# A change to a kernel

A Trainium2 kernel in raw Bass for eight cores. Each change is traced through the code before it is run; then its result is given, and at the end why.

## The inputs

From the reference program:

~~~python
kernel_name = 'mk_seq_postln_d1_jaxref_1024_a810b8'
def setup_inputs(seed: int = 0):
    np.random.seed(seed)
    _w = jnp.asarray
    def _L0_attn_setup():
        import jax, jax.numpy as jnp
        import numpy as np
        D_MODEL = 1024
        NUM_HEADS = 16
        B, S = (1, 4096)
        key = jax.random.key(seed)
        kx, kq, kk, kv, ko = jax.random.split(key, 5)
        std = (1.0 / D_MODEL) ** 0.5
        def trunc(k):
            return std * jax.random.truncated_normal(k, -3.0, 3.0, (D_MODEL, D_MODEL), dtype=jnp.float32)
        return {'x': jax.random.normal(kx, (B, S, D_MODEL), dtype=jnp.float32), 'W_Q': trunc(kq), 'W_K': trunc(kk), 'W_V': trunc(kv), 'W_O': trunc(ko)}
    _L0_attn_in = _L0_attn_setup()
    def _L0_ffn_setup():
        import jax, jax.numpy as jnp
        import numpy as np
        DIM = 1024
        HID = 2816
        E = 8
        TOP_K = 2
        EPS = 1e-06
        def _rmsnorm(x, w):
            var = jnp.mean(jnp.square(x), axis=-1, keepdims=True)
            return x * jax.lax.rsqrt(var + EPS) * w
        key = jax.random.key(seed)
        ks = jax.random.split(key, 5)
        x = jax.random.normal(ks[0], (4, 2048, DIM), dtype=jnp.float32)
        norm_weight = jnp.ones((DIM,), dtype=jnp.float32)
        router_weight = jax.random.normal(ks[1], (E, DIM), dtype=jnp.float32) * 0.02
        gate_up_weight = jax.random.normal(ks[2], (E, 2 * HID, DIM), dtype=jnp.float32) * (0.02 / np.sqrt(E))
        down_weight = jax.random.normal(ks[3], (E, DIM, HID), dtype=jnp.float32) * (0.02 / np.sqrt(E))
        residual_alpha = jnp.float32(1.0)
        return {'x': x, 'norm_weight': norm_weight, 'router_weight': router_weight, 'gate_up_weight': gate_up_weight, 'down_weight': down_weight, 'residual_alpha': residual_alpha}
    _L0_ffn_in = _L0_ffn_setup()
    _d = {
        "L0_attn_x": _L0_attn_in["x"],
        "L0_attn_W_Q": _L0_attn_in["W_Q"],
        "L0_attn_W_K": _L0_attn_in["W_K"],
        "L0_attn_W_V": _L0_attn_in["W_V"],
        "L0_attn_W_O": _L0_attn_in["W_O"],
        "L0_ffn_norm_weight": _L0_ffn_in["norm_weight"],
        "L0_ffn_router_weight": _L0_ffn_in["router_weight"],
        "L0_ffn_gate_up_weight": _L0_ffn_in["gate_up_weight"],
        "L0_ffn_down_weight": _L0_ffn_in["down_weight"],
        "L0_ffn_residual_alpha": _L0_ffn_in["residual_alpha"],
    }
    _x0 = _d["L0_attn_x"]
    _d["L0_attn_x"] = jax.random.normal(jax.random.fold_in(jax.random.key(seed), 1), (4, 4096, 1024), dtype=_x0.dtype)
    del _x0
    return _d
~~~

## The kernel

This version passes the check below. Parts that the changes do not touch are left out, as marked.

~~~python
import numpy as np
import concourse.bass as bass
import concourse.mybir as mybir
from concourse.bass_utils import run_bass_kernel_spmd
F32 = mybir.dt.float32
BF16 = mybir.dt.bfloat16
I32 = mybir.dt.int32
AF = mybir.ActivationFunctionType
ALU = mybir.AluOpType
AX = mybir.AxisListType
D = 1024
S = 4096
B = 4
HID = 2816
E = 8
TOK = 2048
HC = HID // 128
NT = TOK // 128
def steps_of(s):
    full = [[(c, 0, 512, 0)] for c in range(8 * s + 1)] + [[(8 * s + 4, 0, 512, 0)]]
    return full + [[(8 * s + 1, 128, 384, 0)], [(8 * s + 5, 128, 384, 0)],
                   [(8 * s + 2, 256, 256, 0), (8 * s + 6, 256, 256, 256)],
                   [(8 * s + 3, 384, 128, 0), (8 * s + 7, 384, 128, 128)]]
STEPS = [(s, k, p) for s in range(4) for k, p in enumerate(steps_of(s))]
NST = len(STEPS)
S0 = [sum(len(steps_of(x)) for x in range(s)) for s in range(5)]
NPAIR = 8
SHIFT = 36.0
LAST_ROW = {False: ("R", 7), True: ("R", 11)}
UNITS_AT = {
    (0, 4): [("K", 0)],
    (1, 4): [("K", 1)], (1, 6): [("K", 2)], (1, 8): [("K", 3)], (1, 10): [("K", 4)], (1, 12): [("K", 5)],
    (2, 4): [("K", 6)], (2, 5): [("R", 0)], (2, 6): [("K", 7)], (2, 7): [("R", 1)], (2, 8): [("Q", 0)], (2, 9): [("R", 2)],
    (2, 10): [("Q", 1)], (2, 11): [("R", 3)], (2, 12): [("Q", 2)], (2, 13): [("R", 4)], (2, 14): [("Q", 3)], (2, 15): [("R", 5)],
    (2, 16): [("V", 0)], (2, 17): [("R", 6)], (2, 18): [("R", 7)], (2, 19): [("V", 1)], (2, 21): [("V", 2)],
    (3, 4): [("R", 8)], (3, 5): [("V", 3)], (3, 6): [("R", 9)], (3, 8): [("R", 10)], (3, 9): [("V", 4)], (3, 10): [("R", 11)],
    (3, 13): [("V", 5)], (3, 14): [("B", 0)], (3, 17): [("V", 6)], (3, 21): [("V", 7)],
}
LN_STEPS = {1: (7, 9, 11, 13), 2: (8, 12, 16, 20), 3: (8, 12, 16, 20)}
WO_STEPS = {1: (4, 5, 6, 7, 8, 9, 10, 11), 2: (4, 6, 8, 10, 12, 14, 16, 18), 3: (4, 6, 8, 10, 12, 14, 16, 18)}
TR_STEPS = {5: 0, 7: 1, 9: 2, 11: 3, 13: 4, 15: 5, 17: 6, 19: 7}
LG_STEPS = {9: 0, 13: 1, 17: 2, 20: 3}
TAIL = [("W", 0, 24), ("T", 0, 16), ("W", 0, 25), ("T", 0, 17), ("W", 0, 26), ("W", 0, 27), ("L", 0, 8), ("T", 0, 18), ("N", 0, 12),
        ("T", 0, 19), ("W", 0, 28), ("W", 0, 29), ("L", 0, 9), ("T", 0, 20), ("N", 0, 13), ("T", 0, 21), ("W", 0, 30), ("W", 0, 31),
        ("L", 0, 10), ("T", 0, 22), ("N", 0, 14), ("T", 0, 23), ("T", 0, 24), ("L", 0, 11), ("T", 0, 25), ("N", 0, 15)] + [
            ("T", 0, 26), ("L", 0, 12), ("T", 0, 27), ("T", 0, 28), ("L", 0, 13), ("T", 0, 29), ("T", 0, 30), ("L", 0, 14), ("T", 0, 31), ("L", 0, 15)]
def units_at(j, s, k):
    if j < NPAIR - 1:
        return [(u, j + 1, 8 * (j % 2) + i if u == "V" else i) for u, i in UNITS_AT.get((s, k), [])
                if u != "V" or j < NPAIR - 2]
    out = []
    if s > 0 and k in WO_STEPS[s]:
        out.append(("W", 0, 8 * (s - 1) + WO_STEPS[s].index(k)))
    if s > 1 and k in TR_STEPS:
        out.append(("T", 0, 8 * (s - 2) + TR_STEPS[k]))
    if s > 1 and k in LG_STEPS:
        out.append(("L", 0, 4 * (s - 2) + LG_STEPS[k]))
    return out
def first_units():
    out = []
    for hw in range(8):
        out.append(("K", 0, hw))
        if hw % 2 == 0:
            out.append(("Q", 0, hw // 2))
        out += [("V", 0, 2 * hw), ("V", 0, 2 * hw + 1), ("R", 0, hw)]
        if hw % 2 == 0:
            out.append(("R", 0, 8 + hw // 2))
    return out + [("B", 0, 0)]
UNO = {}
UEND = []
for u_ in first_units():
    UNO[u_] = len(UNO)
NFIRST = len(UNO)
for j_ in range(NPAIR):
    for s_, k_, _ in STEPS:
        for u_ in units_at(j_, s_, k_):
            UNO[u_] = len(UNO)
        if k_ == S0[s_ + 1] - S0[s_] - 1:
            UEND.append(len(UNO))
for u_ in TAIL:
    if u_[0] != "N":
        UNO[u_] = len(UNO)
NUNIT = len(UNO)
ROWS = [u for u in UNO if u[0] == "R"]
ROWNO = {u: i for i, u in enumerate(ROWS)}
def token_index(half):
    return np.concatenate([np.arange(128) + 128 * (8 * w + 2 * i + half) for w in range(4) for i in range(4)])
NBIG, NSML = 8, 7
ORDER = [0] + [t for i in range(NSML) for t in (i + 1, NBIG + i)]
TILES = [(512 * t, 512) if t < NBIG else (512 * NBIG + 256 * (t - NBIG), 256) for t in ORDER]
SLOTS = 512 * NBIG + 256 * NSML
ROWS0 = [sum(n // 128 for _, n in TILES[:i]) for i in range(len(TILES) + 1)]
RG = 18
RW = 28
NEV = 3
TURN_AT = [6, 10, 14, 18]
STG = [hc for hc in range(HC) if hc not in (1, 5, 9, 13, 16, 20)]
NSTG = len(STG)
C_IOTA, C_TIE, C_THR, C_HC, C_LOW, C_ID2 = 0, 8, 16, 32, 54, 118
NCST = 120
def build_nc():
    nc = bass.Bass("TRN2", target_bir_lowering=False)
    xw = nc.dram_tensor("xw", [8 * 128, 8 * 512], F32, kind="ExternalInput").ap()
    xo = nc.dram_tensor("xo", [TOK, D], F32, kind="ExternalInput").ap()
    wqk = nc.dram_tensor("wqk", [8 * 128, 2 * D], F32, kind="ExternalInput").ap()
    wv = nc.dram_tensor("wv", [4 * 128, 8 * 256], F32, kind="ExternalInput").ap()
    wo = nc.dram_tensor("wo", [128, 8 * D], F32, kind="ExternalInput").ap()
    am = nc.dram_tensor("am", [128, 256], F32, kind="ExternalInput").ap()
    rtt = nc.dram_tensor("rtt", [128, 8 * E], F32, kind="ExternalInput").ap()
    nwt = nc.dram_tensor("nwt", [128, 8], F32, kind="ExternalInput").ap()
    idn = nc.dram_tensor("idn", [128, 128], F32, kind="ExternalInput").ap()
    blk = nc.dram_tensor("blk", [128, 2], F32, kind="ExternalInput").ap()
    nwb = nc.dram_tensor("nwb", [128, D], F32, kind="ExternalInput").ap()
    alb = nc.dram_tensor("alb", [128, 1], F32, kind="ExternalInput").ap()
    wgu = nc.dram_tensor("wgu", [E * HID, 2 * D], F32, kind="ExternalInput").ap()
    wdn = nc.dram_tensor("wdn", [E * HID, D], F32, kind="ExternalInput").ap()
    cst = nc.dram_tensor("cst", [128, NCST], F32, kind="ExternalInput").ap()
    tri = nc.dram_tensor("tri", [128, 256], F32, kind="ExternalInput").ap()
    xres = nc.dram_tensor("xres", [TOK, D], F32, kind="Internal").ap()
    xs = nc.dram_tensor("xs", [SLOTS, D], BF16, kind="Internal").ap()
    wgub = nc.dram_tensor("wgub", [E * NSTG * 128, 2 * D], BF16, kind="Internal").ap()
    wdnb = nc.dram_tensor("wdnb", [E * NSTG * 128, D], BF16, kind="Internal").ap()
    ys = nc.dram_tensor("ys", [SLOTS, D], F32, kind="Internal").ap()
    out = nc.dram_tensor("out", [TOK, D], F32, kind="ExternalOutput").ap()
    cur = [(nc.sbuf_base + 63) // 64 * 64]
    def place(name, shape, dt):
        off = (cur[0] + 63) // 64 * 64
        cur[0] = off + int(np.prod(shape[1:])) * (2 if dt == BF16 else 4)
        assert cur[0] <= nc.sbuf_top, name
        return nc.alloc_sbuf_tensor_at(name, shape, dt, offset=off).ap()
    def place_at(name, shape, dt, off):
        assert off + int(np.prod(shape[1:])) * (2 if dt == BF16 else 4) <= nc.sbuf_top, name
        return nc.alloc_sbuf_tensor_at(name, shape, dt, offset=off).ap()
# ... lines 134 to 157 left out
    xsb = place("xsb", [128, 8 * 4096], BF16)
    y_sb = place("y_sb", [128, 8 * TOK], BF16)
    oK = (cur[0] + 63) // 64 * 64
    kT, qT, vv = [], [], []
    for i in range(2):
        kT.append(place(f"kT{i}", [128, S], BF16))
        qT.append(place(f"qT{i}", [128, TOK], BF16))
        vv.append(place(f"vv{i}", [128, 32 * 384], BF16))
    pt = [place(f"pt{i}", [128, 1024], BF16) for i in range(3)]
    oW = (cur[0] + 63) // 64 * 64
    wqkb = [place(f"wqkb{i}", [128, 2 * D], BF16) for i in range(2)]
    wvb = [place(f"wvb{i}", [128, 8 * 256], BF16) for i in range(2)]
    sq = [place(f"sq{i}", [128, 512], BF16) for i in range(2)]
    oL = (cur[0] + 63) // 64 * 64
    lnS = place("lnS", [128, 512], F32)
    rden = place("rden", [128, 512], F32)
    endA = cur[0]
    cur[0] = oY
    wob = place("wob", [128, 8 * D], BF16)
# ... lines 177 to 201 left out
    sc = [nc.alloc_psum_tensor(f"sc{i}", [128, 1024], F32).ap() for i in range(2)]
    pa = [nc.alloc_psum_tensor(f"pa{i}", [128, 1024], F32).ap() for i in range(2)]
    pb = [t[:, h * 512:(h + 1) * 512] for t in sc + pa for h in range(2)]
    turned = pb[7].bitcast(BF16)
    def vones(buf, c, hh):
        o = c * 384 + hh // 2 * 192 + hh % 2 * 64
        return vv[buf][:, o:o + 128]
    def sem(name):
        return nc.alloc_semaphore(name=name)
    l_x = [sem(f"l_x{i}") for i in range(8)]
    l_wqk = [sem(f"l_wqk{i}") for i in range(2)]
    l_wv = [sem(f"l_wv{i}") for i in range(2)]
# ... lines 214 to 237 left out
    p_u1 = sem("p_u1")
    p_qk = sem("p_qk")
    p_pv = sem("p_pv")
# ... lines 241 to 248 left out
    a_lnl = sem("a_lnl")
    a_rl = sem("a_rl")
# ... lines 251 to 257 left out
    v_const = sem("v_const")
    v_u1 = sem("v_u1")
    v_msk = sem("v_msk")
    v_dg = sem("v_dg")
    v_bm = sem("v_bm")
    v_bound = sem("v_bound")
    v_y = sem("v_y")
    v_z1 = sem("v_z1")
    v_var = sem("v_var")
    v_xh = sem("v_xh")
# ... lines 268 to 281 left out
    NQK = NPAIR * NST
    ST = [stat[:, i * NT:(i + 1) * NT] for i in range(10)]
    sA, sB, nmean, ssq, lnv, rstd, msq, lnm, r2s = ST[:9]
    def col(a, tt):
        return a[:, tt:tt + 1]
    def masked_no(n):
        j, i = n // NST, n % NST
        s, k, _ = STEPS[i]
        d = max(0, k - 8 * s + 1)
        return 32 * j + 8 * s + (0, 1, 2, 3, 4, 6, 8)[d]
    def unit_bank(slot, u):
        return pb[4 + 2 * ((slot + 1) % 2) + u % 2]
    def tensor_program(e):
        def unit(slot, key):
            kind, j, i = key
            u = UNO[key]
            o = unit_bank(slot, u)
            if u >= 2:
                e.wait_ge(v_u1, u - 1)
            if slot >= 1:
                e.wait_ge(v_y, 2 * slot)
            if kind == "K" or kind == "Q":
                hw = i if kind == "K" else 2 * i
                c0 = D if kind == "K" else 0
                e.wait_ge(l_wqk[j % 2], 16 * (j // 2 + 1))
                e.wait_ge(l_x[hw], 16)
                for dc in range(8):
                    m = e.matmul(o[:, :], wqkb[j % 2][:, c0 + dc * 128:c0 + (dc + 1) * 128],
                                 xsb[:, hw * 4096 + dc * 512:hw * 4096 + (dc + 1) * 512], start=(dc == 0), stop=(dc == 7))
            elif kind == "V":
                g = j // 2 if j == 0 else (j + 1) // 2
                e.wait_ge(l_wv[g % 2], 16 * (g // 2 + 1))
                e.wait_ge(l_x[i // 2], 16)
                for t in range(2):
                    x0 = i // 2 * 4096 + i % 2 * 256 + t * 128
                    for dc in range(8):
                        m = e.matmul(o[:, t * 256:(t + 1) * 256], xsb[:, x0 + dc * 512:x0 + dc * 512 + 128],
                                     wvb[g % 2][:, dc * 256:(dc + 1) * 256], start=(dc == 0), stop=(dc == 7))
            elif kind == "R":
                r = ROWNO[key]
                if r == 0:
                    e.wait_ge(l_blk, 16)
                e.wait_ge(g_sq, r + 1)
                m = e.matmul(o[0:2, :], blkb[:, :], sq[r % 2][:, :], start=True, stop=True)
            elif kind == "B":
                e.wait_ge(v_dg, j + 1)
                m = e.matmul(o[:, 0:2], ones2[:, :], kqm[:, 14:16], start=True, stop=True)
            elif kind == "T":
                tt, half = i // 2, i % 2
                if i == 0:
                    e.wait_ge(l_idn, 16)
                e.wait_ge(v_xh, tt + 1)
                for b in range(4):
                    m = e.transpose(o[:, b * 128:(b + 1) * 128],
                                    xh[tt % 8][:, half * 512 + b * 128:half * 512 + (b + 1) * 128], ident[:, :])
            elif kind == "L":
                e.wait_ge(v_u1, UNO[("T", 0, 2 * i + 1)] + 1)
                for dc in range(8):
                    m = e.matmul(o[:, 0:E], xhT[i % 2][:, dc * 128:(dc + 1) * 128], wrt[:, dc * E:(dc + 1) * E],
                                 start=(dc == 0), stop=(dc == 7))
            else:
                tt, half = i // 2, i % 2
                if i == 0:
                    e.wait_ge(l_wot, 16)
                if i % 8 == 0:
                    e.wait_ge(v_y, 2 * (4 * 7 + tt // 4 + 1))
                for ic in range(8):
                    m = e.matmul(o[:, :], y_sb[:, ic * TOK + tt * 128:ic * TOK + (tt + 1) * 128],
                                 wob[:, ic * D + half * 512:ic * D + half * 512 + 512], start=(ic == 0), stop=(ic == 7))
            m.then_inc(p_u1, 1)
        def scores(n):
            j, i = n // NST, n % NST
            s, k, parts = STEPS[i]
            if n >= 2:
                e.wait_ge(a_exp, n - 1)
            if i == 0:
                e.wait_ge(v_u1, max(UNO[("K", j, 7)], UNO[("Q", j, 3)]) + 1)
            for x, (c, q0, w, c0) in enumerate(parts):
                for hh in range(2):
                    m = e.matmul(sc[n % 2][:, hh * 512 + c0:hh * 512 + c0 + w],
                                 kT[j % 2][hh * 64:(hh + 1) * 64, c * 128:(c + 1) * 128],
                                 qT[j % 2][hh * 64:(hh + 1) * 64, s * 512 + q0:s * 512 + q0 + w], start=True, stop=True)
            m.then_inc(p_qk, 1)
        def values(n):
            j, i = n // NST, n % NST
            s, k, parts = STEPS[i]
            slot = 4 * j + s
            e.wait_ge(a_exp, n + 1)
            if k >= 8 * s:
                e.wait_ge(v_msk, masked_no(n))
            if k == 0:
                e.wait_ge(v_u1, UEND[slot - 1] if slot > 0 else NFIRST)
                if slot >= 2:
                    e.wait_ge(v_y, 2 * (slot - 1))
            last = i + 1 == S0[s + 1]
            for x, (c, q0, w, c0) in enumerate(parts):
                for hh in range(2):
                    m = e.matmul(pa[slot % 2][:, hh * 512 + q0:hh * 512 + 512], vones(j // 2 % 2, c, 2 * (j % 2) + hh),
                                 pt[n % 3][:, hh * 512 + c0:hh * 512 + c0 + w], start=(k == 0 and x == 0),
                                 stop=(last and x == len(parts) - 1))
            m.then_inc(p_pv, 1)
        e.wait_ge(v_const, 1)
        for key in first_units():
            unit(-1, key)
        scores(0)
        for n in range(NQK):
            j, i = n // NST, n % NST
            s, k, _ = STEPS[i]
            if n + 1 < NQK:
                scores(n + 1)
            for key in units_at(j, s, k):
                unit(4 * j + s, key)
            if n > 0:
                values(n - 1)
        values(NQK - 1)
        e.wait_ge(a_exp, NQK)
        for key in TAIL:
            if key[0] != "N":
                unit(32, key)
        e.wait_ge(l_tri, 16)
        e.wait_ge(v_m, 1)
        e.matmul(pb[4][:, 0:128], trib[:, 0:128], mbf[:, :], start=True, stop=True).then_inc(p_rank, 1)
        e.matmul(pb[5][:, 0:128], trib[:, 128:256], mbf[:, :], start=True, stop=True).then_inc(p_rank, 1)
        def turn(r):
            e.wait_ge(l_row[r % 4], 16 * (r // 4 + 1))
            if r > 0:
                e.wait_ge(v_xt, r)
            for dc in range(8):
                m = e.transpose(turned[:, dc * 128:(dc + 1) * 128], xrow[r % 4][:, dc * 128:(dc + 1) * 128], idb[:, :])
            m.then_inc(p_tr, 1)
# ... lines 412 to 449 left out
    def scalar_program(e):
        def bound(j):
            b = bnd[j % 2]
            e.wait_ge(v_bm, j + 1)
            e.activation(b[:, 1:2], b[:, 0:1], AF.Ln, bias=smalls[:, 2:3]).then_inc(a_bl, 1)
            e.wait_ge(a_bl, j + 1)
            e.activation(b[:, 2:3], b[:, 1:2], AF.Exp, scale=0.5).then_inc(a_bd, 1)
        def denominator(slot):
            e.wait_ge(p_pv, slot // 4 * NST + S0[slot % 4 + 1])
            if slot >= 1:
                e.wait_ge(a_rl, slot)
            e.activation(lnS[0:64, :], pa[slot % 2][64:128, 0:512], AF.Ln).then_inc(a_lnl, 1)
            e.activation(lnS[64:128, :], pa[slot % 2][0:64, 512:1024], AF.Ln).then_inc(a_lnl, 1)
            e.wait_ge(a_lnl, 2 * slot + 2)
            if slot >= 1:
                e.wait_ge(v_y, 2 * slot)
            e.activation(rden[:, :], lnS[:, :], AF.Exp, scale=-1.0).then_inc(a_rl, 1)
        def moments(tt):
            e.wait_ge(v_z1, tt + 1)
            if tt >= 1:
                e.wait_ge(a_ssq, tt)
            e.activation(sqd1[:, :], xh[tt % 8][:, :], AF.Square, bias=col(nmean, tt), accum_out=col(ssq, tt)).then_inc(a_ssq, 1)
            e.wait_ge(a_ssq, tt + 1)
            e.activation(col(lnv, tt), col(ssq, tt), AF.Ln, scale=1.0 / D, bias=smalls[:, 0:1]).then_inc(a_lnv, 1)
            e.wait_ge(a_lnv, 2 * tt + 1)
            e.activation(col(rstd, tt), col(lnv, tt), AF.Exp, scale=-0.5).then_inc(a_rstd, 1)
            e.wait_ge(v_var, tt + 1)
            e.activation(col(lnm, tt), col(msq, tt), AF.Ln, scale=1.0 / D, bias=smalls[:, 1:2]).then_inc(a_lnv, 1)
            e.wait_ge(a_lnv, 2 * tt + 2)
            e.activation(col(r2s, tt), col(lnm, tt), AF.Exp, scale=-0.5).then_inc(a_rstd, 1)
        bound(0)
        for n in range(NQK):
            j, i = n // NST, n % NST
            s, k, parts = STEPS[i]
            w = sum(p[2] for p in parts)
            e.wait_ge(p_qk, n + 1)
            if n >= 3:
                e.wait_ge(p_pv, n - 2)
            if i == 0:
                e.wait_ge(v_bound, j + 1)
            e.activation(pt[n % 3].rearrange("p (h q) -> p h q", h=2)[:, :, 0:w],
                         sc[n % 2].rearrange("p (h q) -> p h q", h=2)[:, :, 0:w], AF.Exp, scale=0.125,
                         bias=bnd[j % 2][:, 3:4]).then_inc(a_exp, 1)
            if k == 1 and n > 1:
                denominator(4 * j + s - 1)
            if (s, k) == (3, 17) and j < NPAIR - 1:
                bound(j + 1)
            if j == NPAIR - 1 and s > 0 and k in LN_STEPS[s]:
                moments(4 * (s - 1) + LN_STEPS[s].index(k))
        denominator(4 * NPAIR - 1)
        for tt in range(12, 16):
            moments(tt)
        n = 2 * NT
        e.wait_ge(v_lg, 1)
        e.activation(rw[1][:, :], rw[0][:, :], AF.Exp).then_inc(a_ue, 1)
        for i, (base, nn) in enumerate(TILES):
            for hc in range(HC):
                g = HC * i + hc
# ... lines 508 to 511 left out
        for tt in range(NT):
# ... lines 513 to 521 left out
            e.wait_ge(a_lnv, n)
            e.activation(rs[3][:, tt % 3:tt % 3 + 1], rs[2][:, tt % 3:tt % 3 + 1], AF.Exp, scale=-0.5).then_inc(a_rstd, 1)
            e.wait_ge(v_rstd, tt + 1)
            if tt >= 2:
# ... lines 526 to 528 left out
    def vector_program(e):
        steps = [0]
        def step(op):
            steps[0] += 1
            op.then_inc(v_step, 1)
            e.wait_ge(v_step, steps[0])
        e.memset(ones2[:, :], 1.0)
        e.memset(smalls[:, 0:1], 1e-5)
# ... lines 537 to 542 left out
        e.engine_nop().then_inc(v_const, 1)
        def unit(slot, key):
            kind, j, i = key
            u = UNO[key]
            o = unit_bank(slot, u)
            e.wait_ge(p_u1, u + 1)
            if kind == "K":
                if j >= 2:
                    e.wait_ge(p_qk, (j - 1) * NST)
                e.tensor_copy(kT[j % 2][:, i * 512:(i + 1) * 512], o[:, :]).then_inc(v_u1, 1)
            elif kind == "Q":
                if j >= 2:
                    e.wait_ge(p_qk, (j - 1) * NST)
                e.tensor_copy(qT[j % 2][:, i * 512:(i + 1) * 512], o[:, :]).then_inc(v_u1, 1)
            elif kind == "V":
                g = j // 2 if j == 0 else (j + 1) // 2
                if g >= 2:
                    e.wait_ge(p_pv, 2 * (g - 1) * NST)
                e.tensor_copy(vv[g % 2][:, 2 * i * 384:(2 * i + 2) * 384].rearrange("p (c a w) -> p c a w", c=4, a=3)[:, :, 0:3:2, :],
                              o.rearrange("p (c a w) -> p c a w", c=4, a=2)).then_inc(v_u1, 1)
            elif kind == "R":
                if i == 0 and j > 0:
                    e.wait_ge(p_u1, UNO[("B", j - 1, 0)] + 1)
                e.tensor_reduce(kqm[:, i:i + 1], o[0:2, :], axis=AX.X, op=ALU.max).then_inc(v_u1, 1)
                if (kind, i) == LAST_ROW[j > 0]:
                    e.wait_ge(v_u1, u + 1)
                    step(e.tensor_reduce(kqm[:, 12:13], kqm[:, 0:8], axis=AX.X, op=ALU.max))
                    step(e.tensor_reduce(kqm[:, 13:14], kqm[:, 8:12], axis=AX.X, op=ALU.max))
                    step(e.tensor_tensor(kqm[:, 12:13], kqm[:, 12:13], kqm[:, 13:14], ALU.mult))
                    e.tensor_scalar(kqm[:, 14:16], cs[0:2, C_ID2:C_ID2 + 2], kqm[:, 12:13], None, ALU.mult).then_inc(v_dg, 1)
            elif kind == "B":
                if j >= 2:
                    e.wait_ge(a_exp, (j - 1) * NST)
                e.tensor_reduce(bnd[j % 2][:, 0:1], o[:, 0:2], axis=AX.X, op=ALU.max).then_inc(v_u1, 1)
                e.engine_nop().then_inc(v_bm, 1)
            elif kind == "T":
                tt, half = i // 2, i % 2
                if tt >= 2:
                    e.wait_ge(p_u1, UNO[("L", 0, tt - 2)] + 1)
                e.tensor_copy(xhT[tt % 2][:, half * 512:half * 512 + 512], o[:, :]).then_inc(v_u1, 1)
            elif kind == "L":
                e.wait_ge(a_rstd, 2 * i + 2)
                e.tensor_scalar(lgs[:, i * E:(i + 1) * E], o[:, 0:E], col(r2s, i), None, ALU.mult).then_inc(v_u1, 1)
            else:
                tt, half = i // 2, i % 2
                if half == 0:
                    e.wait_ge(l_xo[tt % 2], 16 * (tt // 2 + 1))
                    if tt >= 8:
                        e.wait_ge(l_xres, 16 * (tt - 7))
                        e.wait_ge(p_u1, UNO[("T", 0, 2 * (tt - 8) + 1)] + 1)
                e.scalar_tensor_tensor(xh[tt % 8][:, half * 512:half * 512 + 512], o[:, :], 1.0,
                                       xot[tt % 2][:, half * 512:half * 512 + 512], ALU.mult, ALU.add,
                                       accum_out=col(sA if half == 0 else sB, tt)).then_inc(v_u1, 1)
                if half == 1:
                    e.wait_ge(v_u1, u + 1)
                    step(e.tensor_scalar(col(nmean, tt), col(sA, tt), col(sB, tt), -1.0 / D, ALU.add, ALU.mult))
                    e.engine_nop().then_inc(v_z1, 1)
        def minus_bound(j):
            e.wait_ge(a_bd, j + 1)
            e.tensor_scalar(bnd[j % 2][:, 3:4], bnd[j % 2][:, 2:3], -0.125, SHIFT, ALU.mult, ALU.add).then_inc(v_bound, 1)
        def weighted(slot):
            j, s = slot // 4, slot % 4
            e.wait_ge(a_rl, slot + 1)
            for hh in range(2):
                e.tensor_tensor(y_sb[hh * 64:(hh + 1) * 64, j * TOK + s * 512:j * TOK + (s + 1) * 512],
                                pa[slot % 2][hh * 64:(hh + 1) * 64, hh * 512:(hh + 1) * 512],
                                rden[hh * 64:(hh + 1) * 64, :], ALU.mult).then_inc(v_y, 1)
        def normed(tt):
            e.wait_ge(a_rstd, 2 * tt + 1)
            e.tensor_scalar(col(msq, tt), col(ssq, tt), col(rstd, tt), col(rstd, tt), ALU.mult, ALU.mult).then_inc(v_var, 1)
            e.tensor_scalar(xh[tt % 8][:, :], xh[tt % 8][:, :], col(nmean, tt), col(rstd, tt), ALU.add, ALU.mult).then_inc(v_xh, 1)
            e.wait_ge(a_rstd, 2 * tt + 2)
            e.wait_ge(v_xh, tt + 1)
            e.scalar_tensor_tensor(ntok[:, tt * D:(tt + 1) * D], xh[tt % 8][:, :], col(r2s, tt), nwsb[:, :],
                                   ALU.mult, ALU.mult).then_inc(v_ntok, 1)
        e.wait_ge(l_cst, 16)
        for key in first_units():
            unit(-1, key)
        minus_bound(0)
        e.wait_ge(l_am, 16)
        for n in range(NQK):
            j, i = n // NST, n % NST
            s, k, parts = STEPS[i]
            slot = 4 * j + s
            for x, (c, q0, w, c0) in enumerate(parts):
                if k >= 8 * s:
                    m0 = 0 if c % 8 < 4 else 128
                    e.wait_ge(a_exp, n + 1)
                    p3 = pt[n % 3].rearrange("p (h q) -> p h q", h=2)[:, :, c0:c0 + 128]
                    e.tensor_tensor(p3, p3, amb[:, m0:m0 + 128].unsqueeze(1).to_broadcast([128, 2, 128]), ALU.mult).then_inc(v_msk, 1)
            for key in units_at(j, s, k):
                unit(slot, key)
            if k == 2 and n > 2:
                weighted(slot - 1)
            if (s, k) == (3, 19) and j < NPAIR - 1:
                minus_bound(j + 1)
            if j == NPAIR - 1 and s == 0 and k == 3:
                e.wait_ge(l_nw, 16)
                e.wait_ge(l_rt, 32)
                for dc in range(8):
                    e.tensor_scalar(wrt[:, dc * E:(dc + 1) * E], wrt[:, dc * E:(dc + 1) * E], nwtb[:, dc:dc + 1], None, ALU.mult)
            if j == NPAIR - 1 and s > 0 and k in LN_STEPS[s]:
                normed(4 * (s - 1) + LN_STEPS[s].index(k))
        weighted(4 * NPAIR - 1)
        for key in TAIL:
            if key[0] == "N":
                normed(key[2])
            else:
                unit(32, key)
        e.wait_ge(v_u1, NUNIT)
        e.wait_ge(l_al, 16)
        step(e.tensor_scalar(alsb[:, :], alsb[:, :], -0.5, 2.0, ALU.max, ALU.min))
        step(e.tensor_scalar_mul(alsb[:, :], alsb[:, :], 0.5))
        def t3(a):
            return a.rearrange("p (t e) -> p t e", e=E)
        def over_e(a):
            return a.unsqueeze(2).to_broadcast([128, NT, E])
        def over_t(a):
            return a.unsqueeze(1).to_broadcast([128, NT, E])
# ... lines 662 to 696 left out
        def s8(i):
            return rs[i][:, 0:E]
        full, rem, key, tmp, give, cf, sm, cum = [s8(i) for i in range(8)]
# ... lines 700 to 740 left out
        slot = rw[7]
# ... lines 742 to 751 left out
        def turned_out(i, tq):
            n = TILES[i][1]
            e.wait_ge(p_tr, ROWS0[i] + tq + 1)
            if i >= 2:
                e.wait_ge(p_u, HC * (i - 1))
            e.tensor_copy(xt[i % 2][:, 0:8 * n].rearrange("p (c t) -> p c t", c=8)[:, :, tq * 128:(tq + 1) * 128],
                          turned.rearrange("p (c t) -> p c t", c=8)).then_inc(v_xt, 1)
# ... lines 759 to 779 left out
        def shift(tt):
            k = tt % 3
            e.wait_ge(a_rstd, 2 * NT + tt + 1)
            e.tensor_tensor(rs[4][:, k:k + 1], rs[0][:, 2 * k:2 * k + 1], rs[3][:, k:k + 1], ALU.mult).then_inc(v_rstd, 1)
        for tt in range(NT):
# ... lines 785 to 798 left out
    def gpsimd_program(e):
        def load_wqk(j):
            e.dma_start(out=wqkb[j % 2][:, :], in_=wqk[j * 128:(j + 1) * 128, :]).then_inc(l_wqk[j % 2], 16)
        def load_wv(g):
            e.dma_start(out=wvb[g % 2][:, :], in_=wv[g * 128:(g + 1) * 128, :]).then_inc(l_wv[g % 2], 16)
        def load_x(hw):
            e.dma_start(out=xsb[:, hw * 4096:(hw + 1) * 4096], in_=xw[hw * 128:(hw + 1) * 128, :]).then_inc(l_x[hw], 16)
        def stage(i):
            ex, k, part = i // (2 * NSTG), i // 2 % NSTG, i % 2
            r0, r1 = (ex * HC + STG[k]) * 128, (ex * NSTG + k) * 128
            if part == 0:
                e.dma_start(out=wgub[r1:r1 + 128, :], in_=wgu[r0:r0 + 128, :]).then_inc(l_stg, 16)
            else:
                e.dma_start(out=wdnb[r1:r1 + 128, :], in_=wdn[r0:r0 + 128, :]).then_inc(l_stg, 16)
# ... lines 813 to 817 left out
        for hw in range(2, 8):
# ... lines 819 to 824 left out
        def square(key):
            _, j, i = key
            r = ROWNO[key]
            src = UNO[("K", j, i)] if i < 8 else UNO[("Q", j, i - 8)]
            e.wait_ge(v_u1, src + 1)
            if r >= 2:
                e.wait_ge(p_u1, UNO[ROWS[r - 2]] + 1)
            t = kT[j % 2][:, i * 512:(i + 1) * 512] if i < 8 else qT[j % 2][:, (i - 8) * 512:(i - 7) * 512]
            e.tensor_tensor(sq[r % 2][:, :], t, t, ALU.mult).then_inc(g_sq, 1)
        for key in ROWS[0:12]:
            square(key)
        staged = 0
        for n in range(NQK):
            j, i = n // NST, n % NST
            s, k, _ = STEPS[i]
            if n == (NPAIR - 1) * NST:
                e.wait_ge(p_u1, UNO[("K", 7, 7)] + 1)
                e.wait_ge(p_u1, UNO[("Q", 7, 3)] + 1)
                e.dma_start(out=wob.rearrange("p (c n) -> p c n", c=8), in_=wo.rearrange("p (c n) -> p c n", c=8)).then_inc(l_wot, 16)
            while staged < min((n + 1) * 2 * E * NSTG // (NQK - 24), 2 * E * NSTG):
                if n > 0:
                    e.wait_ge(p_pv, n)
                stage(staged)
                staged += 1
            for kind, jn, i in units_at(j, s, k):
                if kind == "K" or kind == "Q":
                    square(("R", jn, i if kind == "K" else 8 + i))
                if (kind, i) == ("Q", 3) and jn <= NPAIR - 2:
                    load_wqk(jn + 1)
                    if jn % 2 == 0 and jn + 2 <= 6:
                        e.wait_ge(p_u1, UNO[("V", jn - 2, 15)] + 1)
                        load_wv(jn // 2 + 1)
        e.wait_ge(v_idx, 1)
        e.wait_ge(l_xres, 16 * NT)
        def rows_of(g, table, staged):
            i, hc = g // HC, g % HC
            if hc in STG:
                k = NSTG * ORDER[i] + STG.index(hc)
                return staged, widxs[:, k:k + 1]
            k = HC * ORDER[i] + hc
            return table, widx[:, k:k + 1]
        def load_gu(g):
            if g >= RG:
                e.wait_ge(p_u, g - RG + 1)
            table, rows = rows_of(g, wgu, wgub)
            e.indirect_dma_start(out=gu[g % RG][:, :], out_offset=None, in_=table,
                                 in_offset=bass.IndirectOffsetOnAxis(ap=rows, axis=0)).then_inc(l_gu[g % RG], 16)
        def load_wd(w):
            if w >= RW:
                i = (w - RW) // HC
                e.wait_ge(p_d, 2 * ROWS0[i + 1])
            table, rows = rows_of(w, wdn, wdnb)
            e.indirect_dma_start(out=wd[w % RW][:, :], out_offset=None, in_=table,
                                 in_offset=bass.IndirectOffsetOnAxis(ap=rows, axis=0)).then_inc(l_wd[w % RW], 16)
        e.wait_ge(v_pos, 1)
        e.wait_ge(l_zero, 16)
        for tt in range(NT):
# ... lines 882 to 886 left out
        NG = HC * len(TILES)
# ... lines 888 to 896 left out
        for k in range(NEV):
            e.wait_ge(l_ys[k], 16 * len(range(k, ROWS0[-1], NEV)))
        for tt in range(NT):
            if tt >= 3:
# ... lines 901 to 905 left out
    def sync_program(e):
        e.dma_start(out=cs[:, :], in_=cst[:, :]).then_inc(l_cst, 16)
        e.wait_ge(v_const, 1)
        e.wait_ge(l_x[7], 16)
        e.dma_start(out=xs.rearrange("(p r) (a b) -> p (r a) b", p=128, b=256),
                    in_=zt.unsqueeze(1).to_broadcast([128, SLOTS // 128 * 4, 256])).then_inc(l_zero, 16)
        e.dma_start(out=alsb[:, :], in_=alb[:, :]).then_inc(l_al, 16)
        e.dma_start(out=wrt[:, :], in_=rtt[:, :]).then_inc(l_rt, 16)
        e.dma_start(out=nwtb[:, :], in_=nwt[:, :]).then_inc(l_rt, 16)
        e.wait_ge(p_u1, UNO[("K", 7, 7)] + 1)
        e.wait_ge(p_u1, UNO[("Q", 7, 3)] + 1)
        e.dma_start(out=nwsb[:, :], in_=nwb[:, :]).then_inc(l_nw, 16)
        e.dma_start(out=ident[:, :], in_=idn[:, :]).then_inc(l_idn, 16)
        for i in range(2):
            e.dma_start(out=xot[i][:, :], in_=xo[i * 128:(i + 1) * 128, :]).then_inc(l_xo[i], 16)
        for tt in range(NT):
# ... lines 922 to 926 left out
        def load_rows(i):
            base, n = TILES[i]
            for tq in range(n // 128):
                r = ROWS0[i] + tq
                if r >= 4:
                    e.wait_ge(p_tr, r - 3)
                e.dma_start(out=xrow[r % 4][:, :], in_=xs[base + tq * 128:base + (tq + 1) * 128, :]).then_inc(l_row[r % 4], 16)
# ... lines 934 to 937 left out
        for i, (base, n) in enumerate(TILES):
            if i + 2 < len(TILES):
                load_rows(i + 2)
            for tq in range(n // 128):
                r = ROWS0[i] + tq
                e.wait_ge(v_ev, 2 * (r + 1))
                e.dma_start(out=ys[base + tq * 128:base + (tq + 1) * 128, :], in_=ev[r % NEV][:, :]).then_inc(l_ys[r % NEV], 16)
        e.wait_ge(p_u, HC * len(TILES))
        for tt in range(NT + 2):
            if tt < NT:
# ... lines 948 to 958 left out
        def _(e):
            sync_program(e)
        @block.gpsimd
        def _(e):
            gpsimd_program(e)
        @block.vector
        def _(e):
            vector_program(e)
        @block.scalar
        def _(e):
            scalar_program(e)
        @block.tensor
        def _(e):
            tensor_program(e)
# ... lines 973 to 1018 left out
~~~

## The check

Each version is built for the chip and then run in the instruction-level simulator with its race detector on. The run must end, and the outputs must be finite and agree with the reference within bounds. A version can fail by a data race, a semaphore race, a deadlock, NaN or inf, wrong values, a read of memory that it has not written, or a refusal by the build. The simulator fills memory that was never written with NaN and refuses most reads of bytes that still belong to an earlier tile. The race detector takes semaphore waits and drains, with what follows from them, as order. Queue order serves between TensorE's matmuls and transposes, except in the row-tile case below; on another engine it does not order a compute instruction's write after an earlier compute instruction's read, whatever the distance. It also counts as data races, when nothing orders them, two engines on one PSUM bank and 32-partition quadrant, reads included; two matmuls from different row tiles of one tiling mode into one bank and quadrant; and two Pool instructions in which different Q7 cores both read or both write the same 16 partitions, the cores being counted from each operand's start partition. A wait on an engine's compute instruction covers its earlier compute instructions. Most reads of SBUF or PSUM bytes last written under another tensor's name are refused, padding included.

## Change 1, to the kernel above

~~~diff
--- before.py
+++ after.py
@@ -27,35 +27,41 @@
 NPAIR = 8
 SHIFT = 36.0
 LAST_ROW = {False: ("R", 7), True: ("R", 11)}
-UNITS_AT = {
-    (0, 4): [("K", 0)],
-    (1, 4): [("K", 1)], (1, 6): [("K", 2)], (1, 8): [("K", 3)], (1, 10): [("K", 4)], (1, 12): [("K", 5)],
-    (2, 4): [("K", 6)], (2, 5): [("R", 0)], (2, 6): [("K", 7)], (2, 7): [("R", 1)], (2, 8): [("Q", 0)], (2, 9): [("R", 2)],
-    (2, 10): [("Q", 1)], (2, 11): [("R", 3)], (2, 12): [("Q", 2)], (2, 13): [("R", 4)], (2, 14): [("Q", 3)], (2, 15): [("R", 5)],
-    (2, 16): [("V", 0)], (2, 17): [("R", 6)], (2, 18): [("R", 7)], (2, 19): [("V", 1)], (2, 21): [("V", 2)],
-    (3, 4): [("R", 8)], (3, 5): [("V", 3)], (3, 6): [("R", 9)], (3, 8): [("R", 10)], (3, 9): [("V", 4)], (3, 10): [("R", 11)],
-    (3, 13): [("V", 5)], (3, 14): [("B", 0)], (3, 17): [("V", 6)], (3, 21): [("V", 7)],
-}
-LN_STEPS = {1: (7, 9, 11, 13), 2: (8, 12, 16, 20), 3: (8, 12, 16, 20)}
-WO_STEPS = {1: (4, 5, 6, 7, 8, 9, 10, 11), 2: (4, 6, 8, 10, 12, 14, 16, 18), 3: (4, 6, 8, 10, 12, 14, 16, 18)}
-TR_STEPS = {5: 0, 7: 1, 9: 2, 11: 3, 13: 4, 15: 5, 17: 6, 19: 7}
-LG_STEPS = {9: 0, 13: 1, 17: 2, 20: 3}
-TAIL = [("W", 0, 24), ("T", 0, 16), ("W", 0, 25), ("T", 0, 17), ("W", 0, 26), ("W", 0, 27), ("L", 0, 8), ("T", 0, 18), ("N", 0, 12),
-        ("T", 0, 19), ("W", 0, 28), ("W", 0, 29), ("L", 0, 9), ("T", 0, 20), ("N", 0, 13), ("T", 0, 21), ("W", 0, 30), ("W", 0, 31),
-        ("L", 0, 10), ("T", 0, 22), ("N", 0, 14), ("T", 0, 23), ("T", 0, 24), ("L", 0, 11), ("T", 0, 25), ("N", 0, 15)] + [
-            ("T", 0, 26), ("L", 0, 12), ("T", 0, 27), ("T", 0, 28), ("L", 0, 13), ("T", 0, 29), ("T", 0, 30), ("L", 0, 14), ("T", 0, 31), ("L", 0, 15)]
-def units_at(j, s, k):
-    if j < NPAIR - 1:
-        return [(u, j + 1, 8 * (j % 2) + i if u == "V" else i) for u, i in UNITS_AT.get((s, k), [])
-                if u != "V" or j < NPAIR - 2]
+PAIR_UNITS = ["K0", "K1 K2 R0 K3 R1 K4 R2", "K5 R3 K6 R4 K7 R5 Q0 R6 Q1 R7 Q2 R8 Q3 R9",
+              "V0 R10 V1 R11 V2 V3 V4 B0 V5 V6 V7"]
+LAST_TILES = [[], [0, 1], [2, 3, 4, 5], [6, 7, 8, 9, 10, 11]]
+PARTS = {"K": 4, "Q": 4, "V": 4, "W": 4}
+def tile_units(tt):
+    out = [("W", 0, 2 * tt), ("T", 0, 2 * (tt - 2)), ("W", 0, 2 * tt + 1), ("T", 0, 2 * (tt - 2) + 1), ("L", 0, tt - 3)]
+    return [u for u in out if u[2] >= 0]
+def slot_units(j, s):
+    if j == NPAIR - 1:
+        return [u for tt in LAST_TILES[s] for u in tile_units(tt)]
     out = []
-    if s > 0 and k in WO_STEPS[s]:
-        out.append(("W", 0, 8 * (s - 1) + WO_STEPS[s].index(k)))
-    if s > 1 and k in TR_STEPS:
-        out.append(("T", 0, 8 * (s - 2) + TR_STEPS[k]))
-    if s > 1 and k in LG_STEPS:
-        out.append(("L", 0, 4 * (s - 2) + LG_STEPS[k]))
+    for w in PAIR_UNITS[s].split():
+        if w[0] != "V" or j < NPAIR - 2:
+            out.append((w[0], j + 1, 8 * (j % 2) + int(w[1:]) if w[0] == "V" else int(w[1:])))
     return out
+def plan():
+    at = [[] for _ in range(NPAIR * NST)]
+    for j in range(NPAIR):
+        for s in range(4):
+            parts = [(u, q) for u in slot_units(j, s) for q in range(PARTS.get(u[0], 1))]
+            steps = list(range(3 if j < NPAIR - 1 else 5, S0[s + 1] - S0[s]))
+            for x, p in enumerate(parts):
+                at[j * NST + S0[s] + steps[x * len(steps) // len(parts)]].append(p)
+    return at
+UNITS_AT = plan()
+def ended_at(n):
+    return [u for u, q in UNITS_AT[n] if q == PARTS.get(u[0], 1) - 1]
+LN_AT = {n + 1: u[2] // 2 for n in range(NPAIR * NST) for u in ended_at(n) if u[0] == "W" and u[2] % 2 == 1}
+TAIL = []
+for tt_ in range(12, 16):
+    for u_ in tile_units(tt_):
+        TAIL.append(u_)
+        if u_ == ("W", 0, 2 * tt_) and tt_ > 12:
+            TAIL.append(("N", 0, tt_ - 1))
+TAIL += [("T", 0, 28), ("N", 0, 15), ("T", 0, 29), ("L", 0, 13), ("T", 0, 30), ("T", 0, 31), ("L", 0, 14), ("L", 0, 15)]
 def first_units():
     out = []
     for hw in range(8):
@@ -73,7 +79,7 @@
 NFIRST = len(UNO)
 for j_ in range(NPAIR):
     for s_, k_, _ in STEPS:
-        for u_ in units_at(j_, s_, k_):
+        for u_ in ended_at(j_ * NST + S0[s_] + k_):
             UNO[u_] = len(UNO)
         if k_ == S0[s_ + 1] - S0[s_] - 1:
             UEND.append(len(UNO))
@@ -169,8 +175,8 @@
     wvb = [place(f"wvb{i}", [128, 8 * 256], BF16) for i in range(2)]
     sq = [place(f"sq{i}", [128, 512], BF16) for i in range(2)]
     oL = (cur[0] + 63) // 64 * 64
-    lnS = place("lnS", [128, 512], F32)
-    rden = place("rden", [128, 512], F32)
+    num = place("num", [128, 512], F32)
+    den = place("den", [128, 512], F32)
     endA = cur[0]
     cur[0] = oY
     wob = place("wob", [128, 8 * D], BF16)
@@ -261,6 +267,8 @@
     v_dg = sem("v_dg")
     v_bm = sem("v_bm")
     v_bound = sem("v_bound")
+    v_den = sem("v_den")
+    v_num = sem("v_num")
     v_y = sem("v_y")
     v_z1 = sem("v_z1")
     v_var = sem("v_var")
@@ -293,30 +301,36 @@
         return pb[4 + 2 * ((slot + 1) % 2) + u % 2]
     def tensor_program(e):
         def unit(slot, key):
+            for q in range(PARTS.get(key[0], 1)):
+                unit_part(slot, key, q)
+        def unit_part(slot, key, q):
             kind, j, i = key
             u = UNO[key]
             o = unit_bank(slot, u)
-            if u >= 2:
-                e.wait_ge(v_u1, u - 1)
-            if slot >= 1:
-                e.wait_ge(v_y, 2 * slot)
+            if q == 0:
+                if u >= 2:
+                    e.wait_ge(v_u1, u - 1)
+                if slot >= 1:
+                    e.wait_ge(v_num, 2 * slot)
             if kind == "K" or kind == "Q":
                 hw = i if kind == "K" else 2 * i
                 c0 = D if kind == "K" else 0
-                e.wait_ge(l_wqk[j % 2], 16 * (j // 2 + 1))
-                e.wait_ge(l_x[hw], 16)
-                for dc in range(8):
+                if q == 0:
+                    e.wait_ge(l_wqk[j % 2], 16 * (j // 2 + 1))
+                    e.wait_ge(l_x[hw], 16)
+                for dc in range(2 * q, 2 * q + 2):
                     m = e.matmul(o[:, :], wqkb[j % 2][:, c0 + dc * 128:c0 + (dc + 1) * 128],
                                  xsb[:, hw * 4096 + dc * 512:hw * 4096 + (dc + 1) * 512], start=(dc == 0), stop=(dc == 7))
             elif kind == "V":
                 g = j // 2 if j == 0 else (j + 1) // 2
-                e.wait_ge(l_wv[g % 2], 16 * (g // 2 + 1))
-                e.wait_ge(l_x[i // 2], 16)
-                for t in range(2):
-                    x0 = i // 2 * 4096 + i % 2 * 256 + t * 128
-                    for dc in range(8):
-                        m = e.matmul(o[:, t * 256:(t + 1) * 256], xsb[:, x0 + dc * 512:x0 + dc * 512 + 128],
-                                     wvb[g % 2][:, dc * 256:(dc + 1) * 256], start=(dc == 0), stop=(dc == 7))
+                if q == 0:
+                    e.wait_ge(l_wv[g % 2], 16 * (g // 2 + 1))
+                    e.wait_ge(l_x[i // 2], 16)
+                t = q // 2
+                x0 = i // 2 * 4096 + i % 2 * 256 + t * 128
+                for dc in range(4 * (q % 2), 4 * (q % 2) + 4):
+                    m = e.matmul(o[:, t * 256:(t + 1) * 256], xsb[:, x0 + dc * 512:x0 + dc * 512 + 128],
+                                 wvb[g % 2][:, dc * 256:(dc + 1) * 256], start=(dc == 0), stop=(dc == 7))
             elif kind == "R":
                 r = ROWNO[key]
                 if r == 0:
@@ -341,14 +355,15 @@
                                  start=(dc == 0), stop=(dc == 7))
             else:
                 tt, half = i // 2, i % 2
-                if i == 0:
+                if i == 0 and q == 0:
                     e.wait_ge(l_wot, 16)
-                if i % 8 == 0:
-                    e.wait_ge(v_y, 2 * (4 * 7 + tt // 4 + 1))
-                for ic in range(8):
+                if i % 8 == 0 and q == 0:
+                    e.wait_ge(v_y, 4 * 7 + tt // 4 + 1)
+                for ic in range(2 * q, 2 * q + 2):
                     m = e.matmul(o[:, :], y_sb[:, ic * TOK + tt * 128:ic * TOK + (tt + 1) * 128],
                                  wob[:, ic * D + half * 512:ic * D + half * 512 + 512], start=(ic == 0), stop=(ic == 7))
-            m.then_inc(p_u1, 1)
+            if q == PARTS.get(kind, 1) - 1:
+                m.then_inc(p_u1, 1)
         def scores(n):
             j, i = n // NST, n % NST
             s, k, parts = STEPS[i]
@@ -372,7 +387,7 @@
             if k == 0:
                 e.wait_ge(v_u1, UEND[slot - 1] if slot > 0 else NFIRST)
                 if slot >= 2:
-                    e.wait_ge(v_y, 2 * (slot - 1))
+                    e.wait_ge(v_num, 2 * (slot - 1))
             last = i + 1 == S0[s + 1]
             for x, (c, q0, w, c0) in enumerate(parts):
                 for hh in range(2):
@@ -389,8 +404,8 @@
             s, k, _ = STEPS[i]
             if n + 1 < NQK:
                 scores(n + 1)
-            for key in units_at(j, s, k):
-                unit(4 * j + s, key)
+            for key, q in UNITS_AT[n]:
+                unit_part(4 * j + s, key, q)
             if n > 0:
                 values(n - 1)
         values(NQK - 1)
@@ -455,15 +470,10 @@
             e.wait_ge(a_bl, j + 1)
             e.activation(b[:, 2:3], b[:, 1:2], AF.Exp, scale=0.5).then_inc(a_bd, 1)
         def denominator(slot):
-            e.wait_ge(p_pv, slot // 4 * NST + S0[slot % 4 + 1])
-            if slot >= 1:
-                e.wait_ge(a_rl, slot)
-            e.activation(lnS[0:64, :], pa[slot % 2][64:128, 0:512], AF.Ln).then_inc(a_lnl, 1)
-            e.activation(lnS[64:128, :], pa[slot % 2][0:64, 512:1024], AF.Ln).then_inc(a_lnl, 1)
-            e.wait_ge(a_lnl, 2 * slot + 2)
-            if slot >= 1:
-                e.wait_ge(v_y, 2 * slot)
-            e.activation(rden[:, :], lnS[:, :], AF.Exp, scale=-1.0).then_inc(a_rl, 1)
+            e.wait_ge(v_den, 2 * (slot + 1))
+            e.activation(den[:, :], den[:, :], AF.Ln).then_inc(a_lnl, 1)
+            e.wait_ge(a_lnl, slot + 1)
+            e.activation(den[:, :], den[:, :], AF.Exp, scale=-1.0).then_inc(a_rl, 1)
         def moments(tt):
             e.wait_ge(v_z1, tt + 1)
             if tt >= 1:
@@ -473,6 +483,7 @@
             e.activation(col(lnv, tt), col(ssq, tt), AF.Ln, scale=1.0 / D, bias=smalls[:, 0:1]).then_inc(a_lnv, 1)
             e.wait_ge(a_lnv, 2 * tt + 1)
             e.activation(col(rstd, tt), col(lnv, tt), AF.Exp, scale=-0.5).then_inc(a_rstd, 1)
+        def normed_moments(tt):
             e.wait_ge(v_var, tt + 1)
             e.activation(col(lnm, tt), col(msq, tt), AF.Ln, scale=1.0 / D, bias=smalls[:, 1:2]).then_inc(a_lnv, 1)
             e.wait_ge(a_lnv, 2 * tt + 2)
@@ -490,15 +501,23 @@
             e.activation(pt[n % 3].rearrange("p (h q) -> p h q", h=2)[:, :, 0:w],
                          sc[n % 2].rearrange("p (h q) -> p h q", h=2)[:, :, 0:w], AF.Exp, scale=0.125,
                          bias=bnd[j % 2][:, 3:4]).then_inc(a_exp, 1)
-            if k == 1 and n > 1:
+            if k == 3 and n > 3:
                 denominator(4 * j + s - 1)
-            if (s, k) == (3, 17) and j < NPAIR - 1:
+            if (s, k) == (3, 22) and j < NPAIR - 1:
                 bound(j + 1)
-            if j == NPAIR - 1 and s > 0 and k in LN_STEPS[s]:
-                moments(4 * (s - 1) + LN_STEPS[s].index(k))
+            if n in LN_AT:
+                moments(LN_AT[n])
+            if n - 2 in LN_AT:
+                normed_moments(LN_AT[n - 2])
+        if NQK in LN_AT:
+            moments(LN_AT[NQK])
         denominator(4 * NPAIR - 1)
+        for n in LN_AT:
+            if n + 2 >= NQK:
+                normed_moments(LN_AT[n])
         for tt in range(12, 16):
             moments(tt)
+            normed_moments(tt)
         n = 2 * NT
         e.wait_ge(v_lg, 1)
         e.activation(rw[1][:, :], rw[0][:, :], AF.Exp).then_inc(a_ue, 1)
@@ -600,17 +619,23 @@
         def minus_bound(j):
             e.wait_ge(a_bd, j + 1)
             e.tensor_scalar(bnd[j % 2][:, 3:4], bnd[j % 2][:, 2:3], -0.125, SHIFT, ALU.mult, ALU.add).then_inc(v_bound, 1)
+        def sums_out(slot):
+            e.wait_ge(p_pv, slot // 4 * NST + S0[slot % 4 + 1])
+            e.tensor_copy(den[0:64, :], pa[slot % 2][64:128, 0:512]).then_inc(v_den, 1)
+            e.tensor_copy(den[64:128, :], pa[slot % 2][0:64, 512:1024]).then_inc(v_den, 1)
+        def values_out(slot):
+            e.tensor_copy(num[0:64, :], pa[slot % 2][0:64, 0:512]).then_inc(v_num, 1)
+            e.tensor_copy(num[64:128, :], pa[slot % 2][64:128, 512:1024]).then_inc(v_num, 1)
         def weighted(slot):
             j, s = slot // 4, slot % 4
             e.wait_ge(a_rl, slot + 1)
-            for hh in range(2):
-                e.tensor_tensor(y_sb[hh * 64:(hh + 1) * 64, j * TOK + s * 512:j * TOK + (s + 1) * 512],
-                                pa[slot % 2][hh * 64:(hh + 1) * 64, hh * 512:(hh + 1) * 512],
-                                rden[hh * 64:(hh + 1) * 64, :], ALU.mult).then_inc(v_y, 1)
+            e.wait_ge(v_num, 2 * (slot + 1))
+            e.tensor_tensor(y_sb[:, j * TOK + s * 512:j * TOK + (s + 1) * 512], num[:, :], den[:, :], ALU.mult).then_inc(v_y, 1)
         def normed(tt):
             e.wait_ge(a_rstd, 2 * tt + 1)
             e.tensor_scalar(col(msq, tt), col(ssq, tt), col(rstd, tt), col(rstd, tt), ALU.mult, ALU.mult).then_inc(v_var, 1)
             e.tensor_scalar(xh[tt % 8][:, :], xh[tt % 8][:, :], col(nmean, tt), col(rstd, tt), ALU.add, ALU.mult).then_inc(v_xh, 1)
+        def expert_rows(tt):
             e.wait_ge(a_rstd, 2 * tt + 2)
             e.wait_ge(v_xh, tt + 1)
             e.scalar_tensor_tensor(ntok[:, tt * D:(tt + 1) * D], xh[tt % 8][:, :], col(r2s, tt), nwsb[:, :],
@@ -630,23 +655,38 @@
                     e.wait_ge(a_exp, n + 1)
                     p3 = pt[n % 3].rearrange("p (h q) -> p h q", h=2)[:, :, c0:c0 + 128]
                     e.tensor_tensor(p3, p3, amb[:, m0:m0 + 128].unsqueeze(1).to_broadcast([128, 2, 128]), ALU.mult).then_inc(v_msk, 1)
-            for key in units_at(j, s, k):
+            if k == 1 and n > 1:
+                sums_out(slot - 1)
+            if k == 2 and n > 2:
+                values_out(slot - 1)
+            for key in ended_at(n):
                 unit(slot, key)
-            if k == 2 and n > 2:
+            if k == 4 and n > 4:
                 weighted(slot - 1)
-            if (s, k) == (3, 19) and j < NPAIR - 1:
+            if (s, k) == (3, 24) and j < NPAIR - 1:
                 minus_bound(j + 1)
             if j == NPAIR - 1 and s == 0 and k == 3:
                 e.wait_ge(l_nw, 16)
                 e.wait_ge(l_rt, 32)
                 for dc in range(8):
                     e.tensor_scalar(wrt[:, dc * E:(dc + 1) * E], wrt[:, dc * E:(dc + 1) * E], nwtb[:, dc:dc + 1], None, ALU.mult)
-            if j == NPAIR - 1 and s > 0 and k in LN_STEPS[s]:
-                normed(4 * (s - 1) + LN_STEPS[s].index(k))
+            if n - 1 in LN_AT:
+                normed(LN_AT[n - 1])
+            if n - 3 in LN_AT:
+                expert_rows(LN_AT[n - 3])
+        sums_out(4 * NPAIR - 1)
+        values_out(4 * NPAIR - 1)
+        for n in LN_AT:
+            if n + 1 >= NQK:
+                normed(LN_AT[n])
         weighted(4 * NPAIR - 1)
+        for n in LN_AT:
+            if n + 3 >= NQK:
+                expert_rows(LN_AT[n])
         for key in TAIL:
             if key[0] == "N":
                 normed(key[2])
+                expert_rows(key[2])
             else:
                 unit(32, key)
         e.wait_ge(v_u1, NUNIT)
@@ -846,7 +886,7 @@
                     e.wait_ge(p_pv, n)
                 stage(staged)
                 staged += 1
-            for kind, jn, i in units_at(j, s, k):
+            for kind, jn, i in ended_at(n):
                 if kind == "K" or kind == "Q":
                     square(("R", jn, i if kind == "K" else 8 + i))
                 if (kind, i) == ("Q", 3) and jn <= NPAIR - 2:
~~~

### Trace

1. The diff, hunk by hunk.
 - The unit tables become `PAIR_UNITS`, `LAST_TILES`, `PARTS`, `plan()`, `ended_at`, `LN_AT` and a new `TAIL`. K, Q, V and W units are cut into 4 parts spread over steps.
 - `UNO` and `UEND` number units by the step in which they end.
 - `lnS` and `rden` become `num` and `den`, same shape and place. Semaphores `v_den` and `v_num` are added.
 - TensorE: `unit_part` waits at `q == 0` and increments `p_u1` at the last part. `v_y` waits become `v_num`, or a single count for W.
 - ScalarE: `denominator` works in place on `den`. `moments` is split, and its steps move.
 - VectorE: `sums_out` (k=1), `values_out` (k=2), `weighted` (k=4), with `normed` and `expert_rows` split.
 - Pool squares follow `ended_at(n)`.

2. Step counts. Slot lengths are 6, 14, 22, 30, so NST=72 and NQK=576. For a pair below 7, parts start at k=3. In s=0, K0's 4 parts fall on k=3,3,4,5. In s=1 there are 19 parts over 11 steps, in s=2 35 over 19, in s=3 35 over 27. The last part always lands inside its slot.

3. Does cutting an accumulation group break PSUM? Units of a slot use `pb[4 + 2*((slot+1)%2) + u%2]`, while `values` of that slot write `pa[slot % 2]` and scores write `sc`. At k=0 `values(n-1)` still writes the previous slot's pa, which is the units' pair of banks, but units begin at k=3 or 5. A V unit's second half clears the bank's bits at q=2, after the first half has finished at q=1. The Trainium skill's PSUM page says a first matmul clears bits but not data over its whole bank and quadrants; no other group is open there.

4. Bank reuse. Unit u waits `v_u1 >= u-1` at its first part, so u-2 has left the bank. It also waits `v_num >= 2*slot`; `values_out(slot-1)` reaches exactly 2*slot, and `sums_out(slot-1)` precedes it on VectorE, so the wait covers both readers. `values` at k=0 waits `v_num >= 2*(slot-1)`, the count after slot-2, plus `UEND[slot-1]`. No ScalarE read of pa is left.

5. `den` written again by `sums_out(slot)` after `weighted(slot-1)` read it, both on VectorE: queue order does not order this. `sums_out(slot)` waits for `p_pv` of the slot's last step. That `values` waits `v_msk` for the last mask; the mask is issued at the final k, after `weighted` at k=4 (tightest s=0: mask at k=5). The v_msk wait therefore covers the read, and p_pv carries it back. `num` is ordered by the same wait, since `values_out` follows it.

6. The rest of that chain. `denominator` waits `v_den >= 2*(slot+1)`. Its Exp waits `a_lnl >= slot+1`, one Ln per slot, before overwriting. `weighted` waits `a_rl` and `v_num >= 2*(slot+1)`. Rows match: sums from pa[64:128, 0:512] go to den[0:64], and values pa[0:64, 0:512] to num[0:64]; the other head is mirrored. VectorE takes one PSUM input per copy. `weighted` has two SBUF inputs, both starting at partition 0, and both tiles are written under their own names first.

7. W and the new `v_y` count. `weighted` increments once, so slot 28 gives 29; W0 waits `28 + 0 + 1 = 29`, W8 30, W16 31, W24 32. W0 is at s=1, k=5 and `weighted(28)` at s=1, k=4. W8 sits in s=2, W16 in s=3, W24 in the tail after `weighted(31)`.

8. Could splitting `moments` reorder the shared counts `a_lnv` and `a_rstd`? `moments(tt+1)` must not precede `normed_moments(tt)`. In pair 7, s=1 has 16 parts over 9 steps: W1 ends at k=8, W3 at 13, so LN steps are 9 and s=2 k=0. In s=2 (43 parts, 17 steps) W ends at 8, 12, 16, 20. In s=3 (66 parts, 25 steps) W ends at 8, 12, 16, 20, 24, 28. The least spacing is 4, above the offset of 2, so each tile's two increments come in order.

9. End of the loop. The last LN step is n=575, tile 11: `moments(11)` runs in the loop and NQK is not a key. `normed_moments(11)`, `normed(11)` and `expert_rows(11)` each run once after it. ScalarE runs denominator(31), then `normed_moments(11)`; VectorE runs sums, values, `normed(11)`, weighted, then the rows. `normed(11)` needs a_rstd 23, given by `moments(11)`. No cycle.

10. Deadlock in the pair loop. VectorE k=1 needs the last values of the previous slot, issued by TensorE at k=0. ScalarE k=3 needs `v_den` from k=1; VectorE k=4 needs `a_rl` from k=3. B ends at k=19, or 21 for j=6 (3 parts over 27 steps: 3, 12, 21). `bound` is at 22 and `minus_bound` at 24.

11. Pool. Staging waits `p_pv >= n` before the squares of step n, so an R in the step of its own K would hang. R1 is at k=10 and K1 ends at k=4; R5 is at 10 and K5 ends at 4. Square r waits for R of r-2: K5's waits for R3 at k=5, which needs only K3's square. Rows stay in the order R0 to R11, as do the squares.

12. T, L and tail. T of tile m lies in tile m+2 and L in m+3. T0 is at s=2 k=6, after `normed(0)` at s=1 k=10; T2 at k=10, after `normed(1)` at k=1. In the tail N12 precedes T24, N13 T26, N14 T28, N15 T30, and L9 to L15 all appear. N12 needs a_rstd 25 then 26; ScalarE gives both around `v_var`. `xh[tt % 8]` is rewritten after `p_u1` of unit u, which waited for the evacuation of u-2, so `expert_rows(tt-8)` is covered.

13. Parts of sync_program and the overlays are left out, so uses of `v_y` or `oL` there cannot be read. Among printed lines, the riskiest access is `sums_out` writing `den` over the previous slot's read; `e.wait_ge(p_pv, slot // 4 * NST + S0[slot % 4 + 1])` closes it through `v_msk`. No fault was found, so a pass is forecast.

Verdict before the run: it passes the check (chance of passing: 84 in 100).

### Result

The version passed the check. It also gave the right result on a Trainium2 chip.

## Why change 1 passed

A near version deadlocked:

~~~text
DeadlockException: Deadlock detected!
simulate(): machine quiescent with 5 timeline(s) still parked — deadlock:
  Core 0: ACT waits for DVE, DVE waits for ACT.
  Core 0: ACT is stuck at I-8771 (EventSemaphore, just before kernel.py:487): v_var (Sem223) is 0 and must be >= 1. DVE I-4898 (TensorScalarPtr, kernel.py:630) would add 1, but comes 3 instructions after I-4895, where DVE is stuck; 15 more instructions would add to it.
  Core 0: DVE is stuck at I-4895 (EventSemaphore, just before kernel.py:650): a_exp (Sem203) is 520 and must be >= 521. ACT I-8777 (Activation, kernel.py:500) would add 1, but comes 6 instructions after I-8771, where ACT is stuck; 55 more instructions would add to it.
[cut]
~~~

From that version to this one:

~~~diff
--- before.py
+++ after.py
@@ -484,4 +484,5 @@
             e.wait_ge(a_lnv, 2 * tt + 1)
             e.activation(col(rstd, tt), col(lnv, tt), AF.Exp, scale=-0.5).then_inc(a_rstd, 1)
+        def normed_moments(tt):
             e.wait_ge(v_var, tt + 1)
             e.activation(col(lnm, tt), col(msq, tt), AF.Ln, scale=1.0 / D, bias=smalls[:, 1:2]).then_inc(a_lnv, 1)
@@ -507,10 +508,15 @@
             if n in LN_AT:
                 moments(LN_AT[n])
-        for tt in range(12):
-            if tt not in [LN_AT[n] for n in LN_AT if n < NQK]:
-                moments(tt)
+            if n - 2 in LN_AT:
+                normed_moments(LN_AT[n - 2])
+        if NQK in LN_AT:
+            moments(LN_AT[NQK])
         denominator(4 * NPAIR - 1)
+        for n in LN_AT:
+            if n + 2 >= NQK:
+                normed_moments(LN_AT[n])
         for tt in range(12, 16):
             moments(tt)
+            normed_moments(tt)
         n = 2 * NT
         e.wait_ge(v_lg, 1)
@@ -630,4 +636,5 @@
             e.tensor_scalar(col(msq, tt), col(ssq, tt), col(rstd, tt), col(rstd, tt), ALU.mult, ALU.mult).then_inc(v_var, 1)
             e.tensor_scalar(xh[tt % 8][:, :], xh[tt % 8][:, :], col(nmean, tt), col(rstd, tt), ALU.add, ALU.mult).then_inc(v_xh, 1)
+        def expert_rows(tt):
             e.wait_ge(a_rstd, 2 * tt + 2)
             e.wait_ge(v_xh, tt + 1)
@@ -666,13 +673,19 @@
             if n - 1 in LN_AT:
                 normed(LN_AT[n - 1])
-        for tt in range(12):
-            if tt not in [LN_AT[n - 1] for n in range(NQK) if n - 1 in LN_AT]:
-                normed(tt)
+            if n - 3 in LN_AT:
+                expert_rows(LN_AT[n - 3])
         sums_out(4 * NPAIR - 1)
         values_out(4 * NPAIR - 1)
+        for n in LN_AT:
+            if n + 1 >= NQK:
+                normed(LN_AT[n])
         weighted(4 * NPAIR - 1)
+        for n in LN_AT:
+            if n + 3 >= NQK:
+                expert_rows(LN_AT[n])
         for key in TAIL:
             if key[0] == "N":
                 normed(key[2])
+                expert_rows(key[2])
             else:
                 unit(32, key)
~~~

The riskiest place is the round trip between ScalarE and VectorE for one LayerNorm tile. ScalarE gives `ssq` and `rstd`, VectorE's `normed` answers with `v_var`, and ScalarE goes on to `lnm`. Both queues are in order, so a wait must not stand ahead of an instruction that its answer needs.

W1 ends at slot s=1, k=8 of the last pair, n=518, so `LN_AT` maps 519 to tile 0. In the near version the one `moments(0)` also held `e.wait_ge(v_var, tt + 1)`, ahead of its `lnm` and `r2s` instructions, so ScalarE met that wait at n=519. VectorE reaches `normed(0)` at n=520, behind that step's mask, which waits `e.wait_ge(a_exp, n + 1)`, that is 521. Count 521 is ScalarE's Exp of step 520, queued behind the `v_var` wait. The message prints this pair: `v_var` 0, needs 1; `a_exp` 520, needs 521.

Here `normed_moments(LN_AT[n - 2])` moves the wait to n=521, after the Exps of 520 and 521 are issued. VectorE then passes its mask and runs `normed(0)`, which needs only `a_rstd` 1 from n=519. The rule is from the code and the message: an engine held at a wait issues nothing after it. The version passed in the simulator and was right on a chip.

The trace in hindsight. The forecast was right. Steps 8 and 9 come nearest: they place the LN steps, keep the tiles' counts in order (least spacing 4 against an offset of 2), and check the tail for a cycle. Step 10 looks for a deadlock only in the denominator and bound chains. No step sets the `v_var` wait in the pair loop against the mask's `a_exp` wait, which is the cycle the near version met, so that risk was left open though the code closes it. The result agrees with steps 5 and 6 on `den` and `num`, and with step 7 on the single `v_y` count. Step 13 leaves unprinted `v_y` and overlay uses open; the pass shows no fault there.

To carry over. When work that crosses between two in-order engines is spread over the steps of a loop, write down for each wait which step's instruction answers it, and check that whatever the answering engine waits for first is issued before that wait.
